# Expert-output summation in the FFN stages: the GpSimd pair sum moved to its own scratch, with earlier release of the ScalarE buffers and an earlier softmax exponential

A Trainium2 kernel in raw Bass, reviewed for correctness before it was run.

## The reference

~~~python
import numpy as np
import jax
import jax.numpy as jnp
def _softmax(x, axis=-1):
    return jax.nn.softmax(x, axis=axis)
def _gelu(x):
    return jax.nn.gelu(x, approximate=True)
def _silu(x):
    return jax.nn.silu(x)
def _sigmoid(x):
    return jax.nn.sigmoid(x)
def _layernorm(x, axis=-1, eps=1e-05):
    m = jnp.mean(x, axis=axis, keepdims=True)
    v = jnp.var(x, axis=axis, keepdims=True)
    return (x - m) / jnp.sqrt(v + eps)
def _scatter_add(tgt, idx, src, axis=0):
    return tgt.at[idx].add(src)
def _segment_sum(src, seg, n):
    return jax.ops.segment_sum(src, seg, n)
kernel_name = 'mk_hybrid_d1_jaxref_r8_a8eea0'
def setup_inputs(seed: int=0):
    np.random.seed(seed)
    _w = jnp.asarray
    def _L0_attn_a_setup():
        import jax, jax.numpy as jnp
        import numpy as np
        DIM = 128
        N_HEADS = 16
        HEAD_DIM = DIM // N_HEADS
        def apply_rope(x):
            T, D = (x.shape[-2], x.shape[-1])
            half = D // 2
            theta = 10000.0 ** (-jnp.arange(half, dtype=jnp.float32) / half)
            pos = jnp.arange(T, dtype=jnp.float32)
            freqs = pos[:, None] * theta[None, :]
            cos, sin = (jnp.cos(freqs), jnp.sin(freqs))
            x1 = x[..., :half]
            q = half // 2
            rot = jnp.concatenate([-x1[..., q:], x1[..., :q]], axis=-1)
            x_rot = x1 * cos + rot * sin
            return jnp.concatenate([x_rot, x[..., half:]], axis=-1)
        key = jax.random.key(seed)
        ks = jax.random.split(key, 9)
        B, T = (2, 256)
        s = 0.02
        return {'x': jax.random.normal(ks[0], (B, T, DIM), dtype=jnp.float32), 'Wq': jax.random.normal(ks[1], (DIM, DIM), dtype=jnp.float32) * s, 'bq': jnp.zeros((DIM,), dtype=jnp.float32), 'Wk': jax.random.normal(ks[2], (DIM, HEAD_DIM), dtype=jnp.float32) * s, 'bk': jnp.zeros((HEAD_DIM,), dtype=jnp.float32), 'Wv': jax.random.normal(ks[3], (DIM, HEAD_DIM), dtype=jnp.float32) * s, 'bv': jnp.zeros((HEAD_DIM,), dtype=jnp.float32), 'Wo': jax.random.normal(ks[4], (DIM, DIM), dtype=jnp.float32) * s, 'bo': jnp.zeros((DIM,), dtype=jnp.float32)}
    _L0_attn_a_in = _L0_attn_a_setup()
    def _L0_attn_b_setup():
        import jax, jax.numpy as jnp
        import numpy as np
        B, T, D, P, ALPHA, PR = (4, 512, 128, 64, 4, 64)
        key = jax.random.key(seed)
        ks = jax.random.split(key, 9)
        g = lambda k, shape, scale: jax.random.normal(k, shape, jnp.float32) * scale
        return {'x': jax.random.normal(ks[0], (B, T, D), jnp.float32), 'W_toP': g(ks[1], (D, P), D ** (-0.5)), 'W_U': g(ks[2], (D, P, ALPHA), D ** (-0.5)), 'W_F': g(ks[3], (D, P), D ** (-0.5)), 'W_V': g(ks[4], (P, ALPHA), 1.0), 'W_lam': g(ks[5], (P, PR), P ** (-0.5)), 'B_mat': g(ks[6], (P, PR), P ** (-0.5)), 'C_mat': g(ks[7], (PR, P), PR ** (-0.5)), 'W_fromP': g(ks[8], (P, D), P ** (-0.5))}
    _L0_attn_b_in = _L0_attn_b_setup()
    def _L0_ffn_setup():
        import jax, jax.numpy as jnp
        import numpy as np
        import math
        HID, HD, E, MIN_E = (128, 128, 16, 2)
        B, T = (4, 256)
        IS_CAUSAL = True
        def _l2norm(x, axis):
            return x / jnp.sqrt(jnp.sum(x * x, axis=axis, keepdims=True) + 1e-12)
        def _gating(hidden_states, sim_matrix, gates):
            b, t, c = hidden_states.shape
            flat = hidden_states.reshape(b * t, c)
            logits = _l2norm(flat, -1) @ _l2norm(sim_matrix, 0) - jax.nn.sigmoid(gates)
            gated = jax.nn.relu(logits)
            mask = (gated > 0).astype(gated.dtype)
            inactive = jnp.sum(mask, axis=1) == 0
            _, top_idx = jax.lax.top_k(logits, MIN_E)
            fb = jnp.sum(jax.nn.one_hot(top_idx, E, dtype=mask.dtype), axis=1)
            mask = mask + inactive[:, None].astype(mask.dtype) * fb
            masked = jnp.where(mask > 0, gated, -jnp.inf)
            probs = jax.nn.softmax(masked, axis=-1)
            return probs
        key = jax.random.key(seed)
        ks = jax.random.split(key, 6)
        a_qkv = math.sqrt(6.0 / (HID + HD))
        a_o = math.sqrt(6.0 / (HD + HID))
        return {'hidden_states': jax.random.normal(ks[0], (B, T, HID), jnp.float32), 'sim_matrix': jax.random.normal(ks[1], (HID, E), jnp.float32), 'gates': jnp.zeros((E,), jnp.float32), 'q_proj': jax.random.uniform(ks[2], (E, HID, HD), jnp.float32, -a_qkv, a_qkv), 'k_proj': jax.random.uniform(ks[3], (E, HID, HD), jnp.float32, -a_qkv, a_qkv), 'v_proj': jax.random.uniform(ks[4], (E, HID, HD), jnp.float32, -a_qkv, a_qkv), 'o_proj': jax.random.uniform(ks[5], (E, HD, HID), jnp.float32, -a_o, a_o)}
    _L0_ffn_in = _L0_ffn_setup()
    _d = {'L0_attn_a_x': _L0_attn_a_in['x'], 'L0_attn_a_Wq': _L0_attn_a_in['Wq'], 'L0_attn_a_bq': _L0_attn_a_in['bq'], 'L0_attn_a_Wk': _L0_attn_a_in['Wk'], 'L0_attn_a_bk': _L0_attn_a_in['bk'], 'L0_attn_a_Wv': _L0_attn_a_in['Wv'], 'L0_attn_a_bv': _L0_attn_a_in['bv'], 'L0_attn_a_Wo': _L0_attn_a_in['Wo'], 'L0_attn_a_bo': _L0_attn_a_in['bo'], 'L0_attn_b_W_toP': _L0_attn_b_in['W_toP'], 'L0_attn_b_W_U': _L0_attn_b_in['W_U'], 'L0_attn_b_W_F': _L0_attn_b_in['W_F'], 'L0_attn_b_W_V': _L0_attn_b_in['W_V'], 'L0_attn_b_W_lam': _L0_attn_b_in['W_lam'], 'L0_attn_b_B_mat': _L0_attn_b_in['B_mat'], 'L0_attn_b_C_mat': _L0_attn_b_in['C_mat'], 'L0_attn_b_W_fromP': _L0_attn_b_in['W_fromP'], 'L0_ffn_sim_matrix': _L0_ffn_in['sim_matrix'], 'L0_ffn_gates': _L0_ffn_in['gates'], 'L0_ffn_q_proj': _L0_ffn_in['q_proj'], 'L0_ffn_k_proj': _L0_ffn_in['k_proj'], 'L0_ffn_v_proj': _L0_ffn_in['v_proj'], 'L0_ffn_o_proj': _L0_ffn_in['o_proj']}
    _x0 = _d['L0_attn_a_x']
    _d['L0_attn_a_x'] = jax.random.normal(jax.random.fold_in(jax.random.key(seed), 1), (1, 2048, 128), dtype=_x0.dtype)
    del _x0
    return _d
def reference(L0_attn_a_x, L0_attn_a_Wq, L0_attn_a_bq, L0_attn_a_Wk, L0_attn_a_bk, L0_attn_a_Wv, L0_attn_a_bv, L0_attn_a_Wo, L0_attn_a_bo, L0_attn_b_W_toP, L0_attn_b_W_U, L0_attn_b_W_F, L0_attn_b_W_V, L0_attn_b_W_lam, L0_attn_b_B_mat, L0_attn_b_C_mat, L0_attn_b_W_fromP, L0_ffn_sim_matrix, L0_ffn_gates, L0_ffn_q_proj, L0_ffn_k_proj, L0_ffn_v_proj, L0_ffn_o_proj):
    def _L0_attn_a_ref(x, Wq, bq, Wk, bk, Wv, bv, Wo, bo):
        import jax, jax.numpy as jnp
        import numpy as np
        DIM = 128
        N_HEADS = 16
        HEAD_DIM = DIM // N_HEADS
        def apply_rope(x):
            T, D = (x.shape[-2], x.shape[-1])
            half = D // 2
            theta = 10000.0 ** (-jnp.arange(half, dtype=jnp.float32) / half)
            pos = jnp.arange(T, dtype=jnp.float32)
            freqs = pos[:, None] * theta[None, :]
            cos, sin = (jnp.cos(freqs), jnp.sin(freqs))
            x1 = x[..., :half]
            q = half // 2
            rot = jnp.concatenate([-x1[..., q:], x1[..., :q]], axis=-1)
            x_rot = x1 * cos + rot * sin
            return jnp.concatenate([x_rot, x[..., half:]], axis=-1)
        B, T, C = x.shape
        H, D = (N_HEADS, HEAD_DIM)
        q = (x @ Wq + bq).reshape(B, T, H, D).transpose(0, 2, 1, 3)
        k = x @ Wk + bk
        v = x @ Wv + bv
        q = apply_rope(q)
        k = apply_rope(k)
        att = jnp.einsum('bhqd,bkd->bhqk', q, k) / jnp.sqrt(jnp.float32(D))
        causal = jnp.tril(jnp.ones((T, T), dtype=bool))
        att = jnp.where(causal[None, None], att, jnp.float32(-jnp.inf))
        att = jax.nn.softmax(att, axis=-1)
        out = jnp.einsum('bhqk,bkd->bhqd', att, v)
        out = out.transpose(0, 2, 1, 3).reshape(B, T, C)
        return out @ Wo + bo
    def _L0_attn_b_ref(x, W_toP, W_U, W_F, W_V, W_lam, B_mat, C_mat, W_fromP):
        import jax, jax.numpy as jnp
        import numpy as np
        B, T, D, P, ALPHA, PR = (4, 512, 128, 64, 4, 64)
        pre = jnp.einsum('btd,dp->btp', x, W_toP)
        U = jnp.einsum('btd,dpa->btpa', x, W_U)
        Fg = jax.nn.sigmoid(jnp.einsum('btd,dp->btp', x, W_F))
        Y = U * W_V
        t = Y.sum(-1) + pre
        lam = jax.nn.sigmoid(jnp.einsum('btp,pr->btr', Fg, W_lam))
        u_in = jnp.einsum('btp,pr->btr', t, B_mat)
        def step(s, inp):
            l, u = inp
            s = l * s + u
            return (s, s)
        s0 = jnp.zeros((x.shape[0], PR), x.dtype)
        _, s_seq = jax.lax.scan(step, s0, (lam.transpose(1, 0, 2), u_in.transpose(1, 0, 2)))
        s_seq = s_seq.transpose(1, 0, 2)
        t_tilde = t + jnp.einsum('btr,rp->btp', s_seq, C_mat)
        h = jnp.einsum('btp,pd->btd', t_tilde, W_fromP)
        return h
    def _L0_ffn_ref(hidden_states, sim_matrix, gates, q_proj, k_proj, v_proj, o_proj):
        import jax, jax.numpy as jnp
        import numpy as np
        import math
        HID, HD, E, MIN_E = (128, 128, 16, 2)
        B, T = (4, 256)
        IS_CAUSAL = True
        def _l2norm(x, axis):
            return x / jnp.sqrt(jnp.sum(x * x, axis=axis, keepdims=True) + 1e-12)
        def _gating(hidden_states, sim_matrix, gates):
            b, t, c = hidden_states.shape
            flat = hidden_states.reshape(b * t, c)
            logits = _l2norm(flat, -1) @ _l2norm(sim_matrix, 0) - jax.nn.sigmoid(gates)
            gated = jax.nn.relu(logits)
            mask = (gated > 0).astype(gated.dtype)
            inactive = jnp.sum(mask, axis=1) == 0
            _, top_idx = jax.lax.top_k(logits, MIN_E)
            fb = jnp.sum(jax.nn.one_hot(top_idx, E, dtype=mask.dtype), axis=1)
            mask = mask + inactive[:, None].astype(mask.dtype) * fb
            masked = jnp.where(mask > 0, gated, -jnp.inf)
            probs = jax.nn.softmax(masked, axis=-1)
            return probs
        b, t, c = hidden_states.shape
        rw = _gating(hidden_states, sim_matrix, gates).reshape(b, t, E)
        q = jnp.einsum('btc,ech,bte->bth', hidden_states, q_proj, rw)
        k = jnp.einsum('btc,ech,bte->bth', hidden_states, k_proj, rw)
        v = jnp.einsum('btc,ech,bte->bth', hidden_states, v_proj, rw)
        scale = 1.0 / math.sqrt(HD)
        scores = jnp.einsum('bqh,bkh->bqk', q, k) * scale
        if IS_CAUSAL:
            causal = jnp.tril(jnp.ones((t, t), dtype=bool))
            scores = jnp.where(causal[None], scores, -jnp.inf)
        attn = jax.nn.softmax(scores, axis=-1)
        ao = jnp.einsum('bqk,bkh->bqh', attn, v)
        out = jnp.einsum('bth,ehc,bte->btc', ao, o_proj, rw)
        return out
    x = L0_attn_a_x
    x = x + _L0_attn_a_ref(_layernorm(x, axis=-1), L0_attn_a_Wq, L0_attn_a_bq, L0_attn_a_Wk, L0_attn_a_bk, L0_attn_a_Wv, L0_attn_a_bv, L0_attn_a_Wo, L0_attn_a_bo)
    x = x + _L0_ffn_ref(_layernorm(x, axis=-1), L0_ffn_sim_matrix, L0_ffn_gates, L0_ffn_q_proj, L0_ffn_k_proj, L0_ffn_v_proj, L0_ffn_o_proj)
    x = x + _L0_attn_b_ref(_layernorm(x, axis=-1), L0_attn_b_W_toP, L0_attn_b_W_U, L0_attn_b_W_F, L0_attn_b_W_V, L0_attn_b_W_lam, L0_attn_b_B_mat, L0_attn_b_C_mat, L0_attn_b_W_fromP)
    x = x + _L0_ffn_ref(_layernorm(x, axis=-1), L0_ffn_sim_matrix, L0_ffn_gates, L0_ffn_q_proj, L0_ffn_k_proj, L0_ffn_v_proj, L0_ffn_o_proj)
    return x
_drawn_inputs = setup_inputs
def setup_inputs(seed=0):
    import zlib
    import numpy as np
    out = dict(_drawn_inputs(seed))
    spreads = {'L0_attn_a_bq': (0.0, 0.8),
     'L0_attn_a_bk': (0.0, 0.8),
     'L0_attn_a_bv': (0.0, 0.1),
     'L0_attn_a_bo': (0.0, 0.1),
     'L0_ffn_gates': (0.0, 0.1)}
    factors = {'L0_attn_a_Wq': 8.0,
     'L0_attn_a_Wk': 8.0,
     'L0_attn_a_Wv': 8.0,
     'L0_ffn_q_proj': 3.395,
     'L0_ffn_k_proj': 3.399}
    for name, (base, spread) in spreads.items():
        noise = np.random.default_rng([zlib.crc32(name.encode()), seed]).standard_normal(out[name].shape)
        drawn = base * np.exp(spread * noise) if base else spread * noise
        out[name] = jnp.asarray(drawn.astype(out[name].dtype))
    for name, factor in factors.items():
        out[name] = (out[name] * factor).astype(out[name].dtype)
    return out
~~~

## The kernel before

This version passed the check below.

Parts that the change does not touch are left out, as marked.

~~~python
from contextlib import ExitStack
import concourse.bass as bass
from concourse import mybir
F32 = mybir.dt.float32
BF16 = mybir.dt.bfloat16
F32R = mybir.dt.float32r
U32 = mybir.dt.uint32
ALU = mybir.AluOpType
ACT = mybir.ActivationFunctionType
AX_X = mybir.AxisListType.X
P = 128
T = 2048
D = 128
NT = T // P
GT = 4
GN = GT * P
NG = NT // GT
H = 16
HD = D // H
HH = HD // 2
HB = 4
E = 16
PR = 64
ALPHA = 4
EPS = 1e-5
NORM_EPS = 1e-12
SCALE_A = float(HD) ** -0.5
SCALE_F = float(D) ** -0.5
MASKED = -1e30
PARTS = 3
QK_ROWS = PARTS * PARTS * HD
SHIFT_ROW = 96
QK_PAD = SHIFT_ROW
ST_ROWS = SHIFT_ROW + PARTS
MX_RING, ST_RING, P_RING, PT_RING = 3, 3, 8, 4
XS_RING, XS_HALVES_RING = 2, 3
HI, LO = range(2)
STAGE_A, STAGE_F0, STAGE_B, STAGE_F1 = range(4)
LEAD = 12
PREP_STEPS = 10
OE = 4
SHARES = 2
LAG = 2
Q_RING = 3
# ... lines 45 to 142 left out
FFN_STAGE = (STAGE_F0, STAGE_F1)
SIDE = side_plan()
# ... lines 145 to 195 left out
def hybrid_block_kernel(nc, x, Wq, bq, Wk, bk, Wv, bv, Wo, bo, W_toP, W_U, W_F, W_V, W_lam, B_mat,
                        C_mat, W_fromP, sim, gates, q_proj, k_proj, v_proj, o_proj, cos, sin, out):
    MISC = Uses(misc_order())
    PAIR = Uses(pair_order(), 2)
    BASE = [i * (i + 1) // 2 for i in range(NT + 1)]
    NORM, UPDATE = Uses(norm_order()), Uses(update_order())
    MAX_PLAN = max_plan()
    MX_BASE = [sum(len(max_units(a)) for a in range(i)) for i in range(NT + 1)]
# ... lines 204 to 217 left out
    with ExitStack() as ctx:
        def sb(name, shape, dt=F32):
            return ctx.enter_context(nc.sbuf_tensor(name, shape, dt))
        def sem(name):
            return ctx.enter_context(nc.semaphore(name))
        X = sb("X", [P, NT, D])
# ... lines 224 to 235 left out
        sin_t = sb("sin_t", [P, NT, HH])
        qkv = sb("qkv", [P, GT, D + 2 * HD])
        turn_c = sb("turn_c", [P, GT, H + 1, HH])
        turn_s = sb("turn_s", [P, GT, H + 1, HH])
# ... lines 240 to 262 left out
        sq_junk = sb("sq_junk", [P, GT, D])
        x_inv = sb("x_inv", [P, NT])
        logits = sb("logits", [P, GT, E])
        top = sb("top", [P, GT, 8])
        top_no = sb("top_no", [P, GT, 8], U32)
        top_nof = sb("top_nof", [P, GT, 2])
        pick = sb("pick", [P, 2, GT, E])
        on = sb("on", [P, GT, E])
        gtmp = sb("gtmp", [P, GT, E])
        gexp = sb("gexp", [P, GT, E])
        gcol = sb("gcol", [P, 3, GT])
        rw = sb("rw", [P, NT, E])
        rw_rest = sb("rw_rest", [P, GT, E])
        rw_parts = sb("rw_parts", [P, GT, PARTS, E], BF16)
        rwT = sb("rwT", [PARTS * E, T], BF16)
        spread = sb("spread", [PARTS * E, E, P], BF16)
        xs_halves = sb("xs_halves", [P, XS_HALVES_RING, 2, GN], F32R)
        fqT = sb("fqT", [P, T])
        fkT = sb("fkT", [P, T])
        after_a = q_parts[:, :, :, :].rearrange("p t h c -> p (t h c)").bitcast(F32)
        s_seq = after_a[0:PR, 0:T]
        tt = after_a[0:PR, T:T + GN]
        fv = after_a[:, T + GN:T + GN + NT * D].rearrange("p (t d) -> p t d", d=D)
        at_end = T + GN + NT * D
        fvT = after_a[:, at_end:at_end + GN]
        xs = after_a[:, at_end + GN:at_end + GN + XS_RING * GN].rearrange("p (r n) -> p r n", r=XS_RING)
        fm = sb("fm", [P, NT])
        f_shift = sb("f_shift", [P, NT])
        f_sum = sb("f_sum", [P, NT])
        f_inv = sb("f_inv", [P, NT])
        fp = probs[:, :, :].rearrange("p (a b) n -> p a (b n)", a=2)
        after_q = qT[:, :, :].rearrange("p r n -> p (r n)").bitcast(F32)
        pT = after_q[:, 0:PT_RING * GN].rearrange("p (r n) -> p r n", r=PT_RING)
        at_end = PT_RING * GN
        ao = after_q[:, at_end:at_end + 2 * D].rearrange("p (r d) -> p r d", r=2)
        out_sum = [after_q[:, at_end + 2 * D:at_end + 4 * D].rearrange("p (r d) -> p r d", r=2),
                   sb("out_sum1", [P, 2, D])]
        scaled_out = [o_sb, v_ones[:, :, :].rearrange("p t d -> p (t d)")]
        tT = after_q[0:PR, at_end + 4 * D:at_end + 4 * D + GN]
        aoT = sb("aoT", [P, 2, P], F32R)
        raw = {"q": fqT, "k": fkT, "v": fqT, "o": fkT}
        w_tf = sb("w_tf", [P, P])
        w_u = sb("w_u", [P, PR, ALPHA])
        w_v = sb("w_v", [P, PR, ALPHA])
        w_uv = sb("w_uv", [P, PR])
        w_lam = sb("w_lam", [P, PR])
        w_b = sb("w_b", [PR, PR])
        w_c = sb("w_c", [PR, PR])
        w_p = sb("w_p", [PR, D])
        sigmoids = kT[:, :].bitcast(F32).rearrange("p (a n) -> p a n", a=2)
        fg, lam = sigmoids, sigmoids[0:PR, :, :]
        ident = sb("ident", [P, P])
        ident_b = sb("ident_b", [P, P], BF16)
        mask_b = sb("mask_b", [P, P], BF16)
        ones = sb("ones", [P, P])
        psum = ctx.enter_context(nc.psum_tensor("psum", [P, 8 * GN], F32))
        def bank(n):
            return psum[:, GN * n:GN * n + GN]
        def mx_bank(n):
            return bank(n % MX_RING)
        def st_bank(n):
            return bank(MX_RING + n % ST_RING)
        def pair_bank(key):
            return bank(4 + PAIR.slot(*key))
        misc = bank(7)
        misc_b = misc.bitcast(BF16)
        x_loaded = [sem(f"x_loaded{g}") for g in range(NG)]
        rot_loaded, tab_loaded, a_loaded, wo_loaded, b_loaded = (
            sem(n) for n in ("rot_loaded", "tab_loaded", "a_loaded", "wo_loaded", "b_loaded"))
        f_loaded = {w: sem(f"f_loaded_{w}") for w in "qkvo"}
        w_split = sem("w_split")
        consts = sem("consts")
        pool_step, dve_step = sem("pool_step"), sem("dve_step")
        x_new = sem("x_new")
        var_ready, rstd_ready, xn_ready, xnT_ready = (
            sem(n) for n in ("var_ready", "rstd_ready", "xn_ready", "xnT_ready"))
        sq_ready, x_inv_ready = sem("sq_ready"), sem("x_inv_ready")
        misc_ready = sem("misc_ready")
        sim_sq_ready, sim_var, sim_pow, sim_ready = (
            sem(n) for n in ("sim_sq_ready", "sim_var", "sim_pow", "sim_ready"))
        gates_exp = sem("gates_exp")
        proj_copied, kparts_ready, kT_ready, qparts_ready, qT_ready = (
            sem(n) for n in ("proj_copied", "kparts_ready", "kT_ready", "qparts_ready", "qT_ready"))
        mx_ready, mx_free, m_ready = sem("mx_ready"), sem("mx_free"), sem("m_ready")
        shift_set = [sem(f"shift_set{half}") for half in range(2)]
        st_ready, probs_ready, pv_done, o_copied = (
            sem(n) for n in ("st_ready", "probs_ready", "pv_done", "o_copied"))
        att_ready, attT_ready, wo_copied = sem("att_ready"), sem("attT_ready"), sem("wo_copied")
        logit_copied, gate_arg, gate_exp, rparts_ready, rwT_ready = (
            sem(n) for n in ("logit_copied", "gate_arg", "gate_exp", "rparts_ready", "rwT_ready"))
        rb_ready, xs_ready, xs_used = sem("rb_ready"), sem("xs_ready"), sem("xs_used")
        xs_hi_ready, xs_lo_ready = sem("xs_hi_ready"), sem("xs_lo_ready")
        fqkv_copied, fv_ready = sem("fqkv_copied"), sem("fv_ready")
        fs_ready, fshift_ready, fprobs_ready = (
            sem(n) for n in ("fs_ready", "fshift_ready", "fprobs_ready"))
        pT_filled = sem("pT_filled")
        pT_copied = [sem(f"pT_copied{n}") for n in range(2)]
        pT_used = sem("pT_used")
        ao_ready, aoT_hi_ready, aoT_ready = sem("ao_ready"), sem("aoT_hi_ready"), sem("aoT_ready")
        out_filled, out_scaled = sem("out_filled"), sem("out_scaled")
        out_scaled_act, tile_summed = sem("out_scaled_act"), sem("tile_summed")
        wtf_ready, fg_exp, fg_ready, t_ready = (
            sem(n) for n in ("wtf_ready", "fg_exp", "fg_ready", "t_ready"))
        lam_exp, s_ready, tt_ready = sem("lam_exp"), sem("s_ready"), sem("tt_ready")
        stored = sem("stored")
        def misc_copied(kind, *at):
            if kind == "sim":
                return sim_var, 1
            if kind == "xT":
                return xnT_ready, NORM.n(*at) + 1
            if kind == "proj":
                return proj_copied, 2 * at[0] + at[1] + 1
            if kind == "kT":
                return kT_ready, at[0] + 1
            if kind == "qT":
                return qT_ready, 2 * at[0] + at[1] + 1
            if kind == "shift":
                return shift_set[at[1]], at[0] + 1
            if kind == "oT":
                return att_ready, at[0] + 1
            if kind == "attT":
                return attT_ready, at[0] + 1
            if kind == "wo":
                return wo_copied, at[0] + 1
            if kind in ("tf", "lam", "u", "c"):
                return {"tf": t_ready, "lam": lam_exp, "u": s_ready, "c": tt_ready}[kind], at[0] + 1
            if kind == "h":
                return x_new, x_new_n(STAGE_B, at[0])
            layer = int(at[0] == STAGE_F1)
            if kind == "aoT":
                return aoT_ready, NT * layer + at[1] + 1
            by_group = {"logit": logit_copied, "rT": rwT_ready, "v": fv_ready}
            return by_group[kind], NG * layer + at[1] + 1
        def pT_copies(key):
            own = PAIR.keys[PAIR.slot(*key)::2][:PAIR.n(*key) // 2 + 1]
            return sum(k[0] == "pT" for k in own)
        block = ctx.enter_context(nc.Block())
        @block.sync
# ... lines 401 to 418 left out
        def _(pool):
# ... lines 420 to 435 left out
                pool.wait_ge(sq_ready, NG * layer + g + 1)
                pool.tensor_tensor(x_inv[:, a:b], sq_sum[:, a:b], minus_half[:, 0:GT], ALU.pow).then_inc(x_inv_ready, 1)
            inverse_std(STAGE_A, 0)
            after(pool.memset(mask_b[:, :], 0.0))
            pool.affine_select(out=mask_b[:, :], in_=mask_b[:, :], compare_op=ALU.is_ge, fill=MASKED,
                               base=0, pattern=[[-1, P]], channel_multiplier=1).then_inc(consts, 1)
            pool.memset(ones[:, :], 1.0).then_inc(consts, 1)
            pool.dma_start(w_tf[:, 0:PR], W_toP).then_inc(b_loaded, 16)
            pool.dma_start(w_tf[:, PR:P], W_F).then_inc(b_loaded, 16)
            pool.dma_start(w_u[:, :, :], W_U).then_inc(b_loaded, 16)
            pool.dma_start(w_v[:, :, :], W_V.rearrange("(o p) a -> o p a", o=1).broadcast_to([P, PR, ALPHA])).then_inc(b_loaded, 16)
            pool.dma_start(w_lam[PR:P, :], W_lam).then_inc(b_loaded, 16)
            pool.dma_start(w_b[:, :], B_mat).then_inc(b_loaded, 16)
            pool.dma_start(w_c[:, :], C_mat).then_inc(b_loaded, 16)
            pool.dma_start(w_p[:, :], W_fromP).then_inc(b_loaded, 16)
            inverse_std(STAGE_A, 1)
            pool.wait_ge(sim_var, 1)
            pool.tensor_tensor(sim_sq[:, :], sim_sq[:, :], minus_half[:, :], ALU.pow).then_inc(sim_pow, 1)
            pool.iota(expert_no[:, :], pattern=[[1, E]], base=0, channel_multiplier=0,
                      allow_small_or_imprecise_dtypes=True).then_inc(consts, 1)
            after(pool.memset(spread[:, :, :], 0.0))
            for part in range(PARTS):
                after(pool.affine_select(out=spread[:, :, :], in_=spread[:, :, :], compare_op=ALU.not_equal,
                                         fill=1.0, base=-E * part, pattern=[[-1, E], [0, P]],
                                         channel_multiplier=1))
            def split_weights(w):
                pool.wait_ge(f_loaded[w], 16)
                for piece in range(GT):
                    hi, lo = (fw[w][:, half, OE * piece:OE * piece + OE, :].rearrange("p e d -> p (e d)")
                              for half in (HI, LO))
                    src = raw[w][:, GN * piece:GN * piece + GN]
                    after(pool.tensor_copy(hi, src))
                    pool.tensor_tensor(lo, src, hi.bitcast(F32), ALU.subtract).then_inc(w_split, 1)
            split_weights("q")
            def sum_tile(layer, i):
                n = NT * layer + i
                pool.wait_ge(out_scaled_act, E // SHARES * (n + 1))
                o, half, sums = scaled_out[0], GN // 2, out_sum[i % 2]
                after(pool.tensor_tensor(o[:, :], o[:, :], scaled_out[1], ALU.add))
                after(pool.tensor_tensor(o[:, 0:half], o[:, 0:half], o[:, half:GN], ALU.add))
                after(pool.tensor_tensor(o[:, 0:D], o[:, 0:D], o[:, D:2 * D], ALU.add))
                pool.wait_ge(out_scaled, E // SHARES * (n + 1))
                after(pool.tensor_tensor(sums[:, 0, :], sums[:, 0, :], sums[:, 1, :], ALU.add))
                pool.tensor_tensor(sums[:, 0, :], sums[:, 0, :], o[:, 0:D], ALU.add).then_inc(tile_summed, 1)
            weights = list("kvo")
            for place in places():
                for chain, at, step in SIDE.get(place, ()):
                    if step == 0 and chain in ("prep", "gate", "scan") and (chain, at) != ("prep", (1,)):
                        inverse_std(FFN_STAGE[at[0]] if chain == "gate" else STAGE_B if chain == "scan" else STAGE_A, at[-1])
                        if chain == "prep":
                            split_weights(weights.pop(0))
                    elif chain == "gate" and step == 1:
                        inverse_norm(*at)
                        if weights:
                            split_weights(weights.pop(0))
                if place[0] == "T" and place[3] == 2 and place[2]:
                    sum_tile(place[1], place[2] - 1)
                elif place == ("ffn", place[1], NT - 1):
                    sum_tile(place[1], NT - 1)
        @block.scalar
        def _(act):
            act.dma_start(w_qkv[:, 0:D], Wq).then_inc(a_loaded, 16)
            act.dma_start(w_qkv[:, D:D + HD], Wk).then_inc(a_loaded, 16)
            act.dma_start(w_qkv[:, D + HD:D + 2 * HD], Wv).then_inc(a_loaded, 16)
            for lo, n, b in ((0, D, bq), (D, HD, bk), (D + HD, HD, bv)):
                act.dma_start(b_qkv[:, lo:lo + n], b.rearrange("(o n) -> o n", o=1).broadcast_to([P, n])).then_inc(rot_loaded, 16)
            act.dma_start(b_o[:, :], bo.rearrange("(o n) -> o n", o=1).broadcast_to([P, D])).then_inc(tab_loaded, 16)
            act.dma_start(sim_sb[:, :], sim).then_inc(tab_loaded, 16)
            act.dma_start(gate_sig[:, :], gates.rearrange("(o n) -> o n", o=1).broadcast_to([P, E])).then_inc(tab_loaded, 16)
            act.dma_start(w_o[:, :], Wo).then_inc(wo_loaded, 16)
            def take(*key):
                act.wait_ge(misc_ready, MISC.n(*key) + 1)
            def xT_copy(stage, g):
                take("xT", stage, g)
                act.activation(xnT[:, GN * g:GN * g + GN], misc, ACT.Copy).then_inc(xnT_ready, 1)
            def prep(g, step):
# ... lines 512 to 515 left out
            def kT_copy(g):
                take("kT", g)
                act.activation(kT[0:ST_ROWS, GN * g:GN * g + GN], misc_b[0:ST_ROWS, 0:GN], ACT.Copy).then_inc(kT_ready, 1)
            def q_copy(i, half):
                if i >= Q_RING:
                    act.wait_ge(st_ready, st_n(i - Q_RING + 1, 0))
                take("qT", i, half)
                act.activation(qT[0:QK_PAD, i % Q_RING, 1024 * half:1024 * half + 1024], misc_b[0:QK_PAD, :],
                               ACT.Copy).then_inc(qT_ready, 1)
            def shift_copy(i):
# ... lines 526 to 583 left out
                prep(0, step)
            q_copy(0, 0)
            q_copy(0, 1)
            shift_copy(0)
            for i in range(NT):
                for slot in range(HB * (i + 1)):
                    exp_a(i, slot)
                    beside("A", st_n(i, slot))
            def project(stage, layer, g):
                for e in range(E + LAG):
                    beside("P", layer, g, e)
                    if e < E:
                        k = xs_n(layer, g, e)
                        act.wait_ge(xs_ready, k + 1)
                        if k >= XS_HALVES_RING:
                            act.wait_ge(xs_used, k - XS_HALVES_RING + 1)
                        act.activation(xs_halves[:, k % XS_HALVES_RING, HI, :], xs[:, k % XS_RING, :],
                                       ACT.Copy).then_inc(xs_hi_ready, 1)
                act.wait_ge(xs_used, xs_n(layer, g, E - 1) + 1)
                act.activation(fvT[:, :], bank(5), ACT.Copy).then_inc(fqkv_copied, 1)
                act.activation(fqT[:, GN * g:GN * g + GN], bank(3), ACT.Copy).then_inc(fqkv_copied, 1)
                act.activation(fkT[:, GN * g:GN * g + GN], bank(4), ACT.Copy).then_inc(fqkv_copied, 1)
                take("v", stage, g)
                act.activation(fv[:, GT * g:GT * g + GT, :].rearrange("p a b -> p (a b)"), misc,
                               ACT.Copy).then_inc(fv_ready, 1)
            def exp_f(layer, i):
                n = NT * layer + i
                act.wait_ge(fshift_ready, n + 1)
                if n >= 2:
                    act.wait_ge(pT_used, weighed((n - 2) // NT, (n - 2) % NT))
                act.activation(fp[:, i % 2, 0:P * (i + 1)], psum[:, 0:P * (i + 1)], ACT.Exp,
                               bias=f_shift[:, i:i + 1], scale=SCALE_F, accum_out=f_sum[:, i:i + 1])\
                    .then_inc(fprobs_ready, 1)
            def scale_outputs(stage, layer, i, c):
                n = NT * layer + i
                act.wait_ge(out_filled, n * GT + c + 1)
                if n and c == 1:
                    act.wait_ge(tile_summed, n)
                ps = pair_bank(("out", stage, i, c))
                for e in range(OE):
                    act.activation(scaled_out[c // SHARES][:, D * e:D * e + D], ps[:, D * e:D * e + D], ACT.Copy,
                                   scale=rw[:, i, OE * c + e:OE * c + e + 1]).then_inc(out_scaled_act, 1)
            def aoT_copy(stage, i):
                take("aoT", stage, i)
                n = NT * (stage == STAGE_F1) + i
                if n:
                    act.wait_ge(out_filled, GT * n)
                act.activation(aoT[:, HI, :], misc[:, 0:P], ACT.Copy).then_inc(aoT_hi_ready, 1)
            def pT_copy(stage, layer, i, c):
                n, key = pT_n(layer, i, c), ("pT", stage, i, c)
                w = P * min(GT, i + 1 - GT * c)
                act.wait_ge(pT_filled, n + 1)
                if n >= PT_RING:
                    act.wait_ge(pT_used, n - PT_RING + 1)
                act.activation(pT[:, n % PT_RING, 0:w], pair_bank(key)[:, 0:w], ACT.Copy)\
                    .then_inc(pT_copied[PAIR.slot(*key)], 1)
            def expert_attention(stage, layer):
                for g in range(NG):
                    project(stage, layer, g)
                exp_f(layer, 0)
                for g in range(NG):
                    for i in range(GT * g, GT * g + GT):
                        beside("T", layer, i, 0)
                        if i:
                            aoT_copy(stage, i - 1)
                        for c in range(min(2, i // GT + 1)):
                            pT_copy(stage, layer, i, c)
                        beside("T", layer, i, 1)
                        if i:
                            scale_outputs(stage, layer, i - 1, 1)
                        if i + 1 < NT:
                            exp_f(layer, i + 1)
                        beside("T", layer, i, 2)
                        for c in range(2, i // GT + 1):
                            pT_copy(stage, layer, i, c)
                        if i:
                            scale_outputs(stage, layer, i - 1, 3)
                        beside("T", layer, i, 3)
                aoT_copy(stage, NT - 1)
                for c in range(1, GT, SHARES):
                    scale_outputs(stage, layer, NT - 1, c)
            expert_attention(STAGE_F0, 0)
            expert_attention(STAGE_F1, 1)
        @block.tensor
        def _(pe):
            def fill(*key):
                last = MISC.before(*key)
                if last:
                    pe.wait_ge(*misc_copied(*last))
            def transposes(key, into, pieces, identity):
                fill(*key)
                for o, src in zip(into, pieces):
                    last = pe.transpose(o, src, identity)
                last.then_inc(misc_ready, 1)
            def xT(stage, g):
                pe.wait_ge(xn_ready, NORM.n(stage, g) + 1)
                transposes(("xT", stage, g), [misc[:, P * a:P * a + P] for a in range(GT)],
                           [xn[:, GT * (NORM.n(stage, g) % 2) + a, :] for a in range(GT)], ident[:, :])
            def prep(g, step):
                if step == 2:
                    xT(STAGE_A, g)
                elif step in (3, 4):
                    qkv_of(g, step - 3)
                elif step == 9:
                    k_transposes(g)
            def qkv_of(g, half):
                pe.wait_ge(xnT_ready, NORM.n(STAGE_A, g) + 1)
                w = D + 2 * HD
                fill("proj", g, half)
                for a in range(2):
                    t = GT * g + 2 * half + a
                    last = pe.matmul(misc[:, w * a:w * a + w], xnT[:, P * t:P * t + P], w_qkv[:, :],
                                     start=True, stop=True)
                last.then_inc(misc_ready, 1)
            def k_transposes(g):
                pe.wait_ge(kparts_ready, g + 1)
                transposes(("kT", g), [misc_b[0:ST_ROWS, P * a:P * a + P] for a in range(GT)],
                           [k_parts[:, a, 0:ST_ROWS] for a in range(GT)], ident_b[:, :])
            def q_transposes(i, half):
                pe.wait_ge(qparts_ready, i // GT + 1)
                transposes(("qT", i, half), [misc_b[0:QK_PAD, P * a:P * a + P] for a in range(8)],
                           [q_parts[:, i % (2 * GT), 8 * half + a, :] for a in range(8)], ident_b[:, :])
            def max_scores(i, u):
                h0, nh, k0, nk = max_units(i)[u]
# ... lines 708 to 722 left out
                last.then_inc(mx_ready, 1)
            def shift_rows(i, half):
                pe.wait_ge(m_ready, i + 1)
                fill("shift", i, half)
                for a in range(8):
                    last = pe.transpose(misc_b[SHIFT_ROW:ST_ROWS, P * a:P * a + P],
                                        m_parts[:, i % 2, 8 * half + a, 0:PARTS], ident_b[:, :],
                                        tile_position=(0, SHIFT_ROW))
                last.then_inc(misc_ready, 1)
            def scores(i, slot):
# ... lines 733 to 735 left out
                if slot == 0:
                    for half in range(2):
                        pe.wait_ge(shift_set[half], i + 1)
                if n >= ST_RING:
                    pe.wait_ge(probs_ready, n - ST_RING + 1)
# ... lines 741 to 858 left out
            def project(stage, layer, g):
# ... lines 860 to 863 left out
                for e in range(E + LAG):
# ... lines 865 to 870 left out
                    if e >= LAG:
# ... lines 872 to 874 left out
                        if e == LAG and n > 0:
                            pe.wait_ge(fqkv_copied, 3 * n)
                        for w, b in zip("qkv", (3, 4, 5)):
                            for a, c in ((HI, HI), (HI, LO), (LO, HI)):
                                last = pe.matmul(bank(b), fw[w][:, a, e - LAG, :], xs_halves[:, k % XS_HALVES_RING, c, :],
# ... lines 880 to 898 left out
            def pair_fill(*key):
# ... lines 900 to 902 left out
                elif last:
                    pe.wait_ge(out_scaled_act if last[3] % SHARES else out_scaled,
                               scaled_n(int(last[1] == STAGE_F1), last[2], OE * last[3] + OE - 1) + 1)
            def transpose_probs(stage, layer, i, c):
# ... lines 907 to 966 left out
        def _(dve):
# ... lines 968 to 976 left out
            def moments(stage, g):
# ... lines 978 to 988 left out
                after(last)
                dve.tensor_scalar(var_eps[:, a:b], mean_var[:, a:b, 1], EPS, None, ALU.add).then_inc(var_ready, 1)
            def normalise(stage, g):
                n = NORM.n(stage, g)
# ... lines 993 to 1006 left out
            def prep(g, step):
# ... lines 1008 to 1020 left out
                elif step in (6, 7, 8):
                    q_part(g, step - 6)
            def add_bias(g, half):
                if g == 0 and half == 0:
                    dve.wait_ge(rot_loaded, 16 * 5)
                take("proj", g, half)
                w = D + 2 * HD
                dve.tensor_tensor(qkv[:, 2 * half:2 * half + 2, :],
                                  misc[:, 0:2 * w].rearrange("p (a b) -> p a b", a=2),
                                  b_qkv[:, :].rearrange("p (o b) -> p o b", o=1).broadcast_to([P, 2, w]),
                                  ALU.add).then_inc(proj_copied, 1)
            def rotate(g):
                a, b = GT * g, GT * g + GT
                qk = qkv[:, :, 0:D + HD].rearrange("p t (h d) -> p t h d", d=HD)
                q2 = HH // 2
                hs = [P, GT, H + 1, q2]
# ... lines 1037 to 1040 left out
                after(dve.tensor_tensor(turn_s[:, :, :, q2:HH], qk[:, :, :, 0:q2], sn[:, :, :, q2:HH].broadcast_to(hs), ALU.mult))
                dve.tensor_copy(v_ones[:, a:b, 0:HD], qkv[:, :, D + HD:D + 2 * HD])
                after(dve.tensor_tensor(qk[:, :, :, 0:HH], turn_c[:, :, :, :], turn_s[:, :, :, :], ALU.add))
            def k_part(g, part):
                if part == 0 and g:
                    dve.wait_ge(misc_ready, MISC.n("kT", g - 1) + 1)
                kp = k_parts[:, :, 0:QK_ROWS].rearrange("p t (a b d) -> p t a b d", a=PARTS, b=PARTS)
                src = rest[:, :, H, :] if part else qkv[:, :, D:D + HD]
                outs = [(kp[:, :, :, part, :],
                         src.rearrange("p t (o d) -> p t o d", o=1).broadcast_to([P, GT, PARTS, HD]))]
# ... lines 1051 to 1054 left out
            def q_part(g, part):
# ... lines 1056 to 1058 left out
                qp = q_parts[:, s:s + GT, :, 0:QK_ROWS].rearrange("p t h (a b d) -> p t h a b d", a=PARTS, b=PARTS)
                src = rest[:, :, 0:H, :] if part else qkv[:, :, 0:D].rearrange("p t (h d) -> p t h d", d=HD)
                outs = [(qp[:, t, :, part, :, :],
                         src[:, t, :, :].rearrange("p h (o d) -> p h o d", o=1).broadcast_to([P, H, PARTS, HD]))
# ... lines 1063 to 1089 left out
            def finish_a(i, step):
# ... lines 1091 to 1098 left out
                elif step == 2:
                    take("wo", i)
                    dve.tensor_tensor(wo_out[:, :], misc[:, 0:D], b_o[:, :], ALU.add).then_inc(wo_copied, 1)
                    dve.wait_ge(wo_copied, i + 1)
                    dve.tensor_tensor(X[:, i, :], X[:, i, :], wo_out[:, :], ALU.add).then_inc(x_new, 1)
            dve.memset(q_parts[:, :, :, QK_ROWS:QK_PAD], 0.0)
            dve.memset(k_parts[:, :, QK_ROWS:QK_PAD], 0.0)
# ... lines 1106 to 1108 left out
            def sim_step(step):
# ... lines 1110 to 1112 left out
                elif step == 1:
                    take("sim")
                    dve.tensor_scalar(sim_sq[:, :], misc[:, 0:E], NORM_EPS, None, ALU.add).then_inc(sim_var, 1)
                elif step == 2:
                    dve.wait_ge(gates_exp, 1)
                    after(dve.tensor_scalar(gate_sig[:, :], gate_sig[:, :], 1.0, None, ALU.add))
                    after(dve.reciprocal(gate_sig[:, :], gate_sig[:, :]))
                    dve.wait_ge(sim_pow, 1)
                    dve.tensor_tensor(sim_n[:, :], sim_sb[:, :], sim_sq[:, :], ALU.mult).then_inc(sim_ready, 1)
                elif step == 3:
                    dve.wait_ge(b_loaded, 16 * 8)
                    after(dve.tensor_tensor(w_u[:, :, :], w_u[:, :, :], w_v[:, :, :], ALU.mult))
                    after(dve.tensor_reduce(w_uv[:, :], w_u[:, :, :], AX_X, ALU.add))
                    dve.tensor_tensor(w_tf[:, 0:PR], w_tf[:, 0:PR], w_uv[:, :], ALU.add).then_inc(wtf_ready, 1)
            def gates_of(layer, g):
                n = NG * layer + g
# ... lines 1129 to 1150 left out
                after(dve.tensor_tensor(pick[:, 1, :, :], numbers, top_nof[:, :, 1:2].broadcast_to(eg), ALU.is_equal))
                dve.tensor_tensor(pick[:, 0, :, :], pick[:, 0, :, :], pick[:, 1, :, :], ALU.add)
                dve.tensor_scalar(gcol[:, 0, :], top[:, :, 0], 0.0, None, ALU.is_le)
                after(dve.tensor_scalar(gcol[:, 1, :], top[:, :, 0], 0.0, None, ALU.max))
# ... lines 1155 to 1157 left out
                after(dve.tensor_tensor(pick[:, 0, :, :], pick[:, 0, :, :], col(0), ALU.mult))
                after(dve.tensor_tensor(on[:, :, :], on[:, :, :], pick[:, 0, :, :], ALU.add))
                dve.tensor_tensor(gtmp[:, :, :], gtmp[:, :, :], col(1), ALU.subtract).then_inc(gate_arg, 1)
            def gate_softmax(layer, g):
# ... lines 1162 to 1165 left out
                after(dve.tensor_tensor(w, gexp[:, :, :], on[:, :, :], ALU.mult))
                after(dve.tensor_reduce(gcol[:, 2, :], w, AX_X, ALU.add))
                after(dve.reciprocal(gcol[:, 0, :], gcol[:, 2, :]))
                after(dve.tensor_tensor(w, w, col(0), ALU.mult))
# ... lines 1170 to 1190 left out
            def gate(layer, g, step):
# ... lines 1192 to 1195 left out
                elif step == 1:
                    normalise(stage, g)
                    dve.wait_ge(xn_ready, NORM.n(stage, g) + 1)
                    for t in range(a, b):
                        row = xn[:, GT * (NORM.n(stage, g) % 2) + t - a, :]
                        last = dve.tensor_tensor_reduce(sq_junk[:, t - a, :], row, row, 1.0, 0.0,
                                                        ALU.mult, ALU.add, sq_sum[:, t:t + 1])
                    after(last)
                    dve.tensor_scalar(sq_sum[:, a:b], sq_sum[:, a:b], NORM_EPS, None, ALU.add).then_inc(sq_ready, 1)
                elif step == 3:
                    gates_of(layer, g)
                elif step == 4:
                    gate_softmax(layer, g)
            def add_to_x(g):
                a, b = GT * g, GT * g + GT
                dve.tensor_tensor(X[:, a:b, :], X[:, a:b, :], misc.rearrange("p (t d) -> p t d", t=GT),
                                  ALU.add).then_inc(x_new, 1)
            def scan(g, step):
                if step == 0:
# ... lines 1215 to 1217 left out
                elif step == 4:
                    dve.wait_ge(fg_exp, g + 1)
                    after(dve.tensor_scalar(fg[PR:P, 1, :], fg[PR:P, 0, :], 1.0, None, ALU.add))
                    dve.reciprocal(fg[PR:P, 0, :], fg[PR:P, 1, :]).then_inc(fg_ready, 1)
                elif step == 6:
                    dve.wait_ge(lam_exp, g + 1)
                    after(dve.tensor_scalar(lam[:, 1, :], lam[:, 0, :], 1.0, None, ALU.add))
                    after(dve.reciprocal(lam[:, 0, :], lam[:, 1, :]))
                elif step == 7:
# ... lines 1227 to 1229 left out
                    dve.tensor_tensor_scan(s_seq[:, GN * g:GN * g + GN], lam[:, 0, :], misc[0:PR, :],
                                           s_seq[:, GN * g - 1:GN * g] if g else 0.0, ALU.mult, ALU.add)\
                        .then_inc(s_ready, 1)
                elif step == 8:
                    take("c", g)
                    dve.tensor_tensor(tt[:, :], misc[0:PR, :], tT[:, :], ALU.add).then_inc(tt_ready, 1)
                elif step == 9:
                    take("h", g)
# ... lines 1238 to 1278 left out
            def sum_experts(stage, layer, i, c):
# ... lines 1280 to 1284 left out
                for e in range(OE * c, OE * c + OE):
                    n = scaled_n(layer, i, e)
                    o, src = out_sum[i % 2][:, e % 2, :], ps[:, D * (e % OE):D * (e % OE) + D]
                    if e < 2:
                        dve.tensor_scalar(o, src, rw[:, i, e:e + 1], None, ALU.mult).then_inc(out_scaled, 1)
                    else:
                        dve.wait_ge(out_scaled, n - 1)
                        dve.scalar_tensor_tensor(out=o, in0=src, scalar=rw[:, i, e:e + 1], in1=o,
                                                 op0=ALU.mult, op1=ALU.add).then_inc(out_scaled, 1)
            def add_tile(layer, i):
                dve.wait_ge(tile_summed, NT * layer + i + 1)
                dve.tensor_tensor(X[:, i, :], X[:, i, :], out_sum[i % 2][:, 0, :], ALU.add).then_inc(x_new, 1)
            def aoT_low(stage, layer, i):
                dve.wait_ge(aoT_hi_ready, NT * layer + i + 1)
# ... lines 1299 to 1334 left out
_INS = ["L0_attn_a_x", "L0_attn_a_Wq", "L0_attn_a_bq", "L0_attn_a_Wk", "L0_attn_a_bk", "L0_attn_a_Wv",
# ... lines 1336 to 1339 left out
_OUTS = [((1, 2048, 128), "float32")]
# ... lines 1341 to 1347 left out
def kernel(**inputs):
# ... lines 1349 to 1356 left out
    for name, value in named:
        a = _np.ascontiguousarray(value)
        arrays[f"in_{name}_dram"] = a
        args.append(nc.dram_tensor(f"in_{name}_dram", a.shape, _mybir.dt.from_np(a.dtype), kind="ExternalInput").ap())
    for i, (shape, dtype) in enumerate(_OUTS):
        dt = _mybir.dt.from_np(_np.dtype(dtype))
        args.append(nc.dram_tensor(f"out_{i}_dram", shape, dt, kind="ExternalOutput").ap())
# ... lines 1364 to 1367 left out
~~~

## The change

ScalarE scales half of the expert outputs into two buffers, and GpSimd then folds them and adds them to VectorE's half. The change writes the first fold into scratch laid over the dead `qkv` tensor. The two buffers are therefore free once that one instruction has read them, which a new semaphore, `scaled_read`, signals. ScalarE waits for that signal instead of `tile_summed`, and issues the next tile's exponential ahead of the first scaling, so it no longer stalls on the whole GpSimd chain.

~~~diff
--- before.py
+++ after.py
@@ -296,8 +296,9 @@
         at_end = PT_RING * GN
         ao = after_q[:, at_end:at_end + 2 * D].rearrange("p (r d) -> p r d", r=2)
         out_sum = [after_q[:, at_end + 2 * D:at_end + 4 * D].rearrange("p (r d) -> p r d", r=2),
                    sb("out_sum1", [P, 2, D])]
+        pair_sums = qkv[:, :, :].rearrange("p t w -> p (t w)")[:, 0:GN]
         scaled_out = [o_sb, v_ones[:, :, :].rearrange("p t d -> p (t d)")]
         tT = after_q[0:PR, at_end + 4 * D:at_end + 4 * D + GN]
         aoT = sb("aoT", [P, 2, P], F32R)
         raw = {"q": fqT, "k": fkT, "v": fqT, "o": fkT}
@@ -359,9 +360,9 @@
         pT_copied = [sem(f"pT_copied{n}") for n in range(2)]
         pT_used = sem("pT_used")
         ao_ready, aoT_hi_ready, aoT_ready = sem("ao_ready"), sem("aoT_hi_ready"), sem("aoT_ready")
         out_filled, out_scaled = sem("out_filled"), sem("out_scaled")
-        out_scaled_act, tile_summed = sem("out_scaled_act"), sem("tile_summed")
+        out_scaled_act, scaled_read, tile_summed = sem("out_scaled_act"), sem("scaled_read"), sem("tile_summed")
         wtf_ready, fg_exp, fg_ready, t_ready = (
             sem(n) for n in ("wtf_ready", "fg_exp", "fg_ready", "t_ready"))
         lam_exp, s_ready, tt_ready = sem("lam_exp"), sem("s_ready"), sem("tt_ready")
         stored = sem("stored")
@@ -469,10 +470,11 @@
             split_weights("q")
             def sum_tile(layer, i):
                 n = NT * layer + i
                 pool.wait_ge(out_scaled_act, E // SHARES * (n + 1))
-                o, half, sums = scaled_out[0], GN // 2, out_sum[i % 2]
-                after(pool.tensor_tensor(o[:, :], o[:, :], scaled_out[1], ALU.add))
+                o, half, sums = pair_sums, GN // 2, out_sum[i % 2]
+                pool.tensor_tensor(o[:, :], scaled_out[0][:, :], scaled_out[1], ALU.add).then_inc(scaled_read, 1)
+                pool.wait_ge(scaled_read, n + 1)
                 after(pool.tensor_tensor(o[:, 0:half], o[:, 0:half], o[:, half:GN], ALU.add))
                 after(pool.tensor_tensor(o[:, 0:D], o[:, 0:D], o[:, D:2 * D], ALU.add))
                 pool.wait_ge(out_scaled, E // SHARES * (n + 1))
                 after(pool.tensor_tensor(sums[:, 0, :], sums[:, 0, :], sums[:, 1, :], ALU.add))
@@ -617,9 +619,9 @@
             def scale_outputs(stage, layer, i, c):
                 n = NT * layer + i
                 act.wait_ge(out_filled, n * GT + c + 1)
                 if n and c == 1:
-                    act.wait_ge(tile_summed, n)
+                    act.wait_ge(scaled_read, n)
                 ps = pair_bank(("out", stage, i, c))
                 for e in range(OE):
                     act.activation(scaled_out[c // SHARES][:, D * e:D * e + D], ps[:, D * e:D * e + D], ACT.Copy,
                                    scale=rw[:, i, OE * c + e:OE * c + e + 1]).then_inc(out_scaled_act, 1)
@@ -648,12 +650,12 @@
                             aoT_copy(stage, i - 1)
                         for c in range(min(2, i // GT + 1)):
                             pT_copy(stage, layer, i, c)
                         beside("T", layer, i, 1)
+                        if i + 1 < NT:
+                            exp_f(layer, i + 1)
                         if i:
                             scale_outputs(stage, layer, i - 1, 1)
-                        if i + 1 < NT:
-                            exp_f(layer, i + 1)
                         beside("T", layer, i, 2)
                         for c in range(2, i // GT + 1):
                             pT_copy(stage, layer, i, c)
                         if i:
~~~

## The check

The check is the build for the chip, then a run in the instruction-level simulator with its race detector on. The run must end, and the outputs must be finite and agree with the reference within bounds. The ways it can end:

A. it passes
B. a data race: two accesses to the same memory (SBUF, PSUM or DRAM) that nothing orders, a PSUM bank conflict among them
C. a semaphore race: a wait that different increments can meet, or an increment or clear that is not ordered with a wait and can change what the wait sees
D. deadlock or hang: instructions wait on each other for ever, whether the build finds the cycle, the simulator stops, or the run times out
E. NaN or inf turns up in an output or on the way
F. wrong values: finite, but they differ from the reference by more than the check allows
G. a read of memory that was never written or still holds another tile's data, or an access out of bounds
H. the build refuses the kernel: no space, an operand or instruction that the hardware rules do not allow, or a check of the builder such as low-precision accumulation
I. the chip stops the program with an error

## The review, before the run

**Scratch `pair_sums` against `qkv`.** `qkv` is `[P, GT, D + 2 * HD]`, which is 4 × 144 = 576 fp32 per partition. The slice `[:, 0:GN]` takes 512, the width of `scaled_out[1]` in the same add. Visible uses of `qkv` are `add_bias`, `rotate`, `k_part` and `q_part`, all in stage A preparation. VectorE's last reads precede `qparts_ready`. TensorE waits for it before the q transposes, and attention, projection, `out_filled` and `out_scaled_act` follow. The first `sum_tile` waits for `out_scaled_act` ≥ 8, so the reuse is ordered. Nothing shown touches `qkv` later.

**`scaled_out` buffers.** ScalarE writes them at c = 1 and c = 3, 2 × 4 = 8 increments per tile. GpSimd waits for `E // SHARES * (n + 1)` = 8(n+1), which is exact. The only reader is now the first fold, which increments `scaled_read`. ScalarE waits for `scaled_read` ≥ n before tile n's c = 1, so tiles 0 to n−1 have been read. The c = 3 write follows in program order. For n = 16, the first tile of the second layer, the wait is 16 and sixteen folds precede it.

**`scaled_read` counts.** GpSimd alone increments it, once per `sum_tile`, in order n = 0..31. Its own wait is n + 1, so the second fold sees the first fold's result. That replaces the `after` it removed. No wait exceeds the increments before it.

**Place of least trust: `pair_sums` from tile to tile.** The last add of tile n reads `o[:, 0:D]` and increments `tile_summed`, with no GpSimd wait behind it. The first fold of tile n+1 overwrites those 128 columns. Formerly ScalarE's wait on `tile_summed` ordered the two through `out_scaled_act`; `scaled_read` does not cover the last add.

What remains is write-after-read on one in-order engine. Both instructions use the same partitions, so each Q7 core finishes its share of the read before starting the write. This is not the cross-core stale read that the Trainium skill's GPSIMD Engine Reference warns of. A second order may exist: `add_tile` on VectorE waits for `tile_summed`, and later VectorE results feed the next tile's `out_filled`. It holds if `add_tile` precedes `aoT_low`, or the shift needed by `exp_f`, in the omitted loop. If it does not, and the detector refuses same-engine write-after-read, this is a race.

**`out_sum`.** GpSimd updates `out_sum[i % 2]`. VectorE reads it in `add_tile` after `tile_summed` ≥ n + 1 and reuses the slot two tiles later. VectorE's own wait keeps this safe without ScalarE's.

**`exp_f(i + 1)` before `scale_outputs(i - 1, 1)`.** `exp_f` needs `fshift_ready`, and `pT_used` for tile i−1. The latter was already met when `aoT_copy(i - 1)` ran earlier in the iteration. A cycle needs TensorE to place the scores of tile i+1 behind a pair-bank fill that waits for the c = 1 scaling. The later pT copies already came after `exp_f` on ScalarE, so scores queued behind the weighing of those copies would have hung before. Scores behind only a pT transpose cannot be excluded, but that is an unlikely order. Banks 0–3 (scores) and 4–5 (pairs) remain disjoint.

**`rw` reuse.** The second layer's gate overwrites `rw` after `x_new`, which follows `tile_summed`, which follows all ScalarE scaling of that tile. Still ordered.

**Numerics, dtypes, space.** The sums and their order are identical. `qkv` is fp32. Every column read was written by the first fold. There is no new SBUF and one more semaphore.

Chances: A 59%, B 28%, C 1%, D 6%, E 1%, F 2%, G 1%, H 1%, I 1%.

Forecast: A.

## The result

The version failed with a data race.

~~~text
RaceCondition: Single-core race (core 0)
WRITE(qkv) without proper synchronization with prior op READ(qkv) which is Pool instruction #75, but this WRITE is only synchronized with Pool instructions through #74.
Prior Instruction I-201 :  PL TensorTensor wait:S[pool_step]>=27 out=[dt.float32@qT_set+2304:[[3072, 128], [1, 128]]] in=[dt.float32@qT_set+2304:[[3072, 128], [1, 128]], dt.float32@qkv_set:[[576, 128], [1, 128]]] op=AluOpType.add  update:S[tile_summed]++1
Current Instruction I-203 :  PL TensorTensor wait:S[out_scaled_act]>=16 out=[dt.float32@qkv_set:[[576, 128], [1, 512]]] in=[dt.float32@o_sb_set:[[512, 128], [1, 512]], dt.float32@v_ones_set:[[512, 128], [1, 512]]] op=AluOpType.add  update:S[scaled_read]++1
~~~

## The repair

A later version passed the same check. Against the failing version:

~~~diff
--- before.py
+++ after.py
@@ -464,18 +464,20 @@
                 for piece in range(GT):
                     hi, lo = (fw[w][:, half, OE * piece:OE * piece + OE, :].rearrange("p e d -> p (e d)")
                               for half in (HI, LO))
                     src = raw[w][:, GN * piece:GN * piece + GN]
                     after(pool.tensor_copy(hi, src))
                     pool.tensor_tensor(lo, src, hi.bitcast(F32), ALU.subtract).then_inc(w_split, 1)
             split_weights("q")
             def sum_tile(layer, i):
                 n = NT * layer + i
+                if n:
+                    pool.wait_ge(tile_summed, n)
                 pool.wait_ge(out_scaled_act, E // SHARES * (n + 1))
                 o, half, sums = pair_sums, GN // 2, out_sum[i % 2]
                 pool.tensor_tensor(o[:, :], scaled_out[0][:, :], scaled_out[1], ALU.add).then_inc(scaled_read, 1)
                 pool.wait_ge(scaled_read, n + 1)
                 after(pool.tensor_tensor(o[:, 0:half], o[:, 0:half], o[:, half:GN], ALU.add))
                 after(pool.tensor_tensor(o[:, 0:D], o[:, 0:D], o[:, D:2 * D], ALU.add))
                 pool.wait_ge(out_scaled, E // SHARES * (n + 1))
                 after(pool.tensor_tensor(sums[:, 0, :], sums[:, 0, :], sums[:, 1, :], ALU.add))
                 pool.tensor_tensor(sums[:, 0, :], sums[:, 0, :], o[:, 0:D], ALU.add).then_inc(tile_summed, 1)
~~~

## Why

**The fault.** The last instruction of `sum_tile` reads the new scratch: `pool.tensor_tensor(sums[:, 0, :], sums[:, 0, :], o[:, 0:D], ALU.add).then_inc(tile_summed, 1)`. The first instruction of the next `sum_tile` writes it: `pool.tensor_tensor(o[:, :], scaled_out[0][:, :], scaled_out[1], ALU.add).then_inc(scaled_read, 1)`. Here `o` is `pair_sums`, a single buffer on `qkv` shared by every tile. The read covers columns 0 to 127 and the write covers columns 0 to 511.

**The trips.** The current instruction waits for `S[out_scaled_act]>=16`. The code's wait is `E // SHARES * (n + 1)` = 8(n + 1), so n = 1. The prior instruction updates `tile_summed` and writes at `qT_set+2304`. That offset is `PT_RING * GN + 2 * D` = 2048 + 256, which is `out_sum[0]`. It is the closing add of tile 0.

**Why nothing orders them.** At the first fold of tile 1, GpSimd waits only for `out_scaled_act`. ScalarE reached that count after waiting for `scaled_read` ≥ 1. That semaphore is incremented by tile 0's first fold, several instructions before its closing add. The closing add's own wait, `S[pool_step]>=27`, covers earlier Pool work, which fits "only synchronized with Pool instructions through #74". The add itself is #75, and the detector does not accept program order between these two GpSimd instructions in its place.

**Why the earlier version passed.** There `o` was `scaled_out[0]`, and the same closing add also had no GpSimd wait behind it. But ScalarE executed `act.wait_ge(tile_summed, n)` before the next tile's scaling, and GpSimd then waited for that scaling. The round trip through ScalarE ordered the closing add before the next fold. The change to `act.wait_ge(scaled_read, n)` rightly released the ScalarE buffers early, and removed this order as well.

**The repair.** It adds two lines at the head of `sum_tile`: `if n:` and `pool.wait_ge(tile_summed, n)`. `tile_summed` is incremented once per `sum_tile`, by the closing add. A count of n therefore means that the closing adds of tiles 0 to n − 1 have completed. The wait cannot deadlock on itself, because those increments come earlier in GpSimd's own stream. It is a real dependency, so it cures the fault rather than hiding it. ScalarE still waits for `scaled_read` and not for `tile_summed`, so the early release survives.

**What has no part in it.** The repair leaves the `exp_f` move, the `scaled_read` counts and the `qkv` overlay unchanged, and that version passed. It also leaves the weakened ScalarE wait, whose part was to remove the order that the new GpSimd wait restores.

**Not settled.** The message reports one pair, tile 0 against tile 1. The same lines repeat for every later tile, but whether another chain orders some of those pairs is not shown. A second scratch buffer used in alternation would be another possible cure, but needs its own check of the order two tiles back (not run).

## On a chip

Probably only the checker objects. The Trainium skill's GPSIMD Engine Reference says that each core serves its own 16 partitions and starts the next instruction once it finishes its share of the last, and both instructions start at the same partition and cover all 128, so each core should have read its columns before it overwrites them. That is an inference; the hazard the page reports as measured is a read of partitions that another core wrote, and no chip run is shown.

## The review in hindsight

The review found the exact pair, and named it as the place of least trust: "The first fold of tile n+1 overwrites those 128 columns. Formerly ScalarE's wait on `tile_summed` ordered the two through `out_scaled_act`; `scaled_read` does not cover the last add." It even gave the condition for a race, yet forecast A with 28% on B.

The step that went wrong was to lean on a remark that is true in itself: "What remains is write-after-read on one in-order engine." That argues about what the silicon would do, whereas the check asks whether a wait orders the two accesses. The review left open whether the detector would accept program order, and still leaned to a pass with nothing to show that it would. Its fallback through `add_tile` rested on lines left out, so it could not close the suspicion; the run shows that no such chain ordered tile 0 before tile 1.

The visible code pointed the other way. In `sum_tile` the one wait between the closing add and the next fold is on `out_scaled_act`, and in the ScalarE lines shown the one wait on a semaphore that `sum_tile` increments is on `scaled_read`, which is signalled too early. The removed line was the only visible order for the pair, and no replacement was added.

The checks on `qkv`, the semaphore counts, `out_sum` and the reordering of `exp_f` are consistent with the repaired version passing with those lines unchanged.

## What to carry to other kernels

When a wait is weakened to release one buffer earlier, list every other pair of accesses that the old wait ordered in passing, including pairs on a single engine that were ordered only by a round trip through another. For a single scratch buffer reused on each trip, find the wait that puts the last read of one trip before the first write of the next. Program order on one engine did not satisfy the race detector here; a wait on the semaphore that the last reader increments did.
